# Running context snapshot moved to the scalar engine, with per-head interleaved value and normaliser columns and a smaller head mask

A Trainium2 kernel in raw Bass, reviewed for correctness before it was run.

## The reference

~~~python
import numpy as np
import jax
import jax.numpy as jnp
def _softmax(x, axis=-1):
    return jax.nn.softmax(x, axis=axis)
def _gelu(x):
    return jax.nn.gelu(x, approximate=True)
def _silu(x):
    return jax.nn.silu(x)
def _sigmoid(x):
    return jax.nn.sigmoid(x)
def _layernorm(x, axis=-1, eps=1e-05):
    m = jnp.mean(x, axis=axis, keepdims=True)
    v = jnp.var(x, axis=axis, keepdims=True)
    return (x - m) / jnp.sqrt(v + eps)
def _scatter_add(tgt, idx, src, axis=0):
    return tgt.at[idx].add(src)
def _segment_sum(src, seg, n):
    return jax.ops.segment_sum(src, seg, n)
kernel_name = 'mk_prb_d1_jaxref_r4_421ae0'
def setup_inputs(seed: int=0):
    np.random.seed(seed)
    _w = jnp.asarray
    def _L0_attn_setup():
        import jax, jax.numpy as jnp
        import numpy as np
        D_MODEL = 256
        N_HEADS = 16
        HEAD_DIM = D_MODEL // N_HEADS
        BUCKET = 64
        key = jax.random.key(seed)
        k1, k2, k3 = jax.random.split(key, 3)
        B, T = (4, 1024)
        x = jax.random.normal(k1, (B, T, D_MODEL), dtype=jnp.float32)
        W_qkv = jax.random.normal(k2, (3 * D_MODEL, D_MODEL), dtype=jnp.float32) * D_MODEL ** (-0.5)
        W_out = jax.random.normal(k3, (D_MODEL, D_MODEL), dtype=jnp.float32) * D_MODEL ** (-0.5)
        return {'x': x, 'W_qkv': W_qkv, 'W_out': W_out}
    _L0_attn_in = _L0_attn_setup()
    def _L0_ffn_setup():
        import jax, jax.numpy as jnp
        import numpy as np
        BLOCK = 16
        _GRID = jnp.array([0.0, 0.5, 1.0, 1.5, 2.0, 3.0, 4.0, 6.0], dtype=jnp.float32)
        _MID = jnp.array([0.25, 0.75, 1.25, 1.75, 2.5, 3.5, 5.0], dtype=jnp.float32)
        def fp4_quant_dequant(x):
            shape = x.shape
            xb = x.reshape(shape[:-1] + (shape[-1] // BLOCK, BLOCK))
            scale = jnp.max(jnp.abs(xb), axis=-1, keepdims=True) / 6.0
            scale = jnp.maximum(scale, jnp.float32(1e-12))
            xn = xb / scale
            idx = jnp.searchsorted(_MID, jnp.abs(xn))
            q = _GRID[idx] * jnp.sign(xn) * scale
            return q.reshape(shape)
        def fp4_linear(x, w):
            xq = fp4_quant_dequant(x)
            wq = fp4_quant_dequant(w)
            return jnp.einsum('bsk,nk->bsn', xq, wq)
        key = jax.random.key(seed)
        k1, k2, k3, k4 = jax.random.split(key, 4)
        H, I = (256, 704)
        x = jax.random.normal(k1, (4, 1024, H), dtype=jnp.float32)
        w_gate = jax.random.normal(k2, (I, H), dtype=jnp.float32) * 0.02
        w_up = jax.random.normal(k3, (I, H), dtype=jnp.float32) * 0.02
        w_down = jax.random.normal(k4, (H, I), dtype=jnp.float32) * 0.02
        return {'x': x, 'w_gate': w_gate, 'w_up': w_up, 'w_down': w_down}
    _L0_ffn_in = _L0_ffn_setup()
    _d = {'L0_attn_x': _L0_attn_in['x'], 'L0_attn_W_qkv': _L0_attn_in['W_qkv'], 'L0_attn_W_out': _L0_attn_in['W_out'], 'L0_ffn_w_gate': _L0_ffn_in['w_gate'], 'L0_ffn_w_up': _L0_ffn_in['w_up'], 'L0_ffn_w_down': _L0_ffn_in['w_down']}
    _x0 = _d['L0_attn_x']
    _d['L0_attn_x'] = jax.random.normal(jax.random.fold_in(jax.random.key(seed), 1), (8, 2048, 256), dtype=_x0.dtype)
    del _x0
    return _d
def reference(L0_attn_x, L0_attn_W_qkv, L0_attn_W_out, L0_ffn_w_gate, L0_ffn_w_up, L0_ffn_w_down):
    def _L0_attn_ref(x, W_qkv, W_out):
        import jax, jax.numpy as jnp
        import numpy as np
        D_MODEL = 256
        N_HEADS = 16
        HEAD_DIM = D_MODEL // N_HEADS
        BUCKET = 64
        B, T, _ = x.shape
        qkv = x @ W_qkv.T
        qkv = qkv.reshape(B, T, 3 * N_HEADS, HEAD_DIM).transpose(0, 2, 1, 3)
        q, k, v = jnp.split(qkv, 3, axis=1)
        q = jax.nn.softmax(q, axis=-1) * HEAD_DIM ** (-0.5)
        k = jnp.exp(k)
        n = T // BUCKET
        bucket = lambda t: t.reshape(B, N_HEADS, n, BUCKET, HEAD_DIM)
        b_q, b_k, b_v = (bucket(q), bucket(k), bucket(v))
        b_k_sum = jnp.sum(b_k, axis=-2)
        b_k_cumsum = jnp.cumsum(b_k_sum, axis=-2)
        b_k_cumsum = jnp.pad(b_k_cumsum, ((0, 0), (0, 0), (1, 0), (0, 0)))[:, :, :-1]
        context = jnp.einsum('bhnsd,bhnse->bhnde', b_k, b_v)
        context = jnp.cumsum(context, axis=-3)
        context = jnp.pad(context, ((0, 0), (0, 0), (1, 0), (0, 0), (0, 0)))[:, :, :-1]
        den = jnp.einsum('bhnsd,bhnd->bhns', b_q, b_k_cumsum)
        D_inv = 1.0 / jnp.maximum(den, 1e-06)
        attn = jnp.einsum('bhnsd,bhnde,bhns->bhnse', b_q, context, D_inv)
        xo = attn.reshape(B, N_HEADS, T, HEAD_DIM)
        xo = xo.transpose(0, 2, 1, 3).reshape(B, T, D_MODEL)
        return xo @ W_out.T
    def _L0_ffn_ref(x, w_gate, w_up, w_down):
        import jax, jax.numpy as jnp
        import numpy as np
        BLOCK = 16
        _GRID = jnp.array([0.0, 0.5, 1.0, 1.5, 2.0, 3.0, 4.0, 6.0], dtype=jnp.float32)
        _MID = jnp.array([0.25, 0.75, 1.25, 1.75, 2.5, 3.5, 5.0], dtype=jnp.float32)
        def fp4_quant_dequant(x):
            shape = x.shape
            xb = x.reshape(shape[:-1] + (shape[-1] // BLOCK, BLOCK))
            scale = jnp.max(jnp.abs(xb), axis=-1, keepdims=True) / 6.0
            scale = jnp.maximum(scale, jnp.float32(1e-12))
            xn = xb / scale
            idx = jnp.searchsorted(_MID, jnp.abs(xn))
            q = _GRID[idx] * jnp.sign(xn) * scale
            return q.reshape(shape)
        def fp4_linear(x, w):
            xq = fp4_quant_dequant(x)
            wq = fp4_quant_dequant(w)
            return jnp.einsum('bsk,nk->bsn', xq, wq)
        gate = fp4_linear(x, w_gate)
        y = fp4_linear(x, w_up)
        h = jax.nn.silu(gate) * y
        return fp4_linear(h, w_down)
    x = L0_attn_x
    xn = _layernorm(x, axis=-1)
    x = x + _L0_attn_ref(xn, L0_attn_W_qkv, L0_attn_W_out) + _L0_ffn_ref(xn, L0_ffn_w_gate, L0_ffn_w_up, L0_ffn_w_down)
    return x
_drawn_inputs = setup_inputs
def setup_inputs(seed=0):
    import zlib
    import numpy as np
    out = dict(_drawn_inputs(seed))
    spreads = {}
    factors = {}
    for name, (base, spread) in spreads.items():
        noise = np.random.default_rng([zlib.crc32(name.encode()), seed]).standard_normal(out[name].shape)
        drawn = base * np.exp(spread * noise) if base else spread * noise
        out[name] = jnp.asarray(drawn.astype(out[name].dtype))
    for name, factor in factors.items():
        out[name] = (out[name] * factor).astype(out[name].dtype)
    return out
~~~

## The kernel before

This version passed the check below.

Parts that the change does not touch are left out, as marked.

~~~python
import concourse.bass as bass
from concourse import mybir
from contextlib import ExitStack
def linear_attention_fp4_ffn_block(nc, x, wqkv_t, wout_t, wgate, wup, wdown, out):
    fp32, fp16, bf16, i32, u16 = mybir.dt.float32, mybir.dt.float16, mybir.dt.bfloat16, mybir.dt.int32, mybir.dt.uint16
    ALU = mybir.AluOpType
    ACT = mybir.ActivationFunctionType
    AX = mybir.AxisListType
    ABSMAX = bass.bass_isa.ReduceOp.absmax
    P = 128
    NTOK, D = x.shape
    NT = NTOK // P
    NP = NT // 2
    HEADS, HD = 16, 16
    BUCKET = 64
    SEQ = 2048
    SEQ_TILES = SEQ // BUCKET
    KC = D // P
    HG = 2
    HH = HEADS // (2 * HG)
    VW = HH * HD
    CW = VW + HH
    SW = CW + HH
    F = wgate.shape[0]
    FH = F // 2
    BL = 16
    XB, FB = D // BL, F // BL
    HT = 2 * F // P
    FC = F // P
    FR = F - FC * P
    WR = 8
    WP = F // WR
    XS = 2.0 ** 11
    EPS = 1e-5
    SIX = 1.0 / 6.0
    TINY = 1e-12
    MSQ = float((0.185 * 2.0 ** 22) ** 0.5)
    MROUND = 563.0 * 8192.0 + 4096.0
    SIX_TIE = SIX * (1.0 + 2.5 * 2.0 ** -23)
    TIE = 1.0 - 2.0 ** -22
    UNTIE = 1.0 - 2.5 * 2.0 ** -23
    GRID16 = 1.5 * 2.0 ** 32
    XCH = 8
    STORE_LAG = 3
    LOAD_LEAD = 4
    MATRICES = (("gate", WP, WR * D), ("up", WP, WR * D), ("down", P, KC * F))
    ctx = ExitStack()
    with ctx:
        def sb(name, shape, dt=fp32):
            return ctx.enter_context(nc.sbuf_tensor(name, shape, dt))
        def pb(name):
            return ctx.enter_context(nc.psum_tensor(name, [P, 512], fp32))
        def sem(name):
            return ctx.enter_context(nc.semaphore(name))
# ... lines 55 to 65 left out
        mat_val = [w[:, :, :].rearrange("p c n -> p (c n)") for w in (raw_gate, raw_up, raw_down)]
        mat_mid = [sb(f"{name}_mid", [rows, width]) for name, rows, width in MATRICES]
        mat_mag = [sb(f"{name}_mag", [rows, width], bf16) for name, rows, width in MATRICES]
        q_rows = sb("q_rows", [P, 2, 2, WR * D], fp16)
        q_flat = q_rows[:, :, :, :].rearrange("p m s k -> p (m s k)")
        q_cols = sb("q_cols", [P, KC, 3 * F], fp16)
        wblk = sb("wblk", [P, 3, 4, WR * XB])
        amax = sb("amax", [P, 5])
        gmax = sb("gmax", [P, 5])
        pow2 = sb("pow2", [P, 5])
        wscale = sb("wscale", [P, 5])
        c_q = sb("c_q", [P, 1])
        c_g = sb("c_g", [P, 1])
        c_o = sb("c_o", [P, 1])
        c_d = sb("c_d", [P, 1])
        c_gu = sb("c_gu", [P, 1])
        h_floor = sb("h_floor", [P, 1])
        ident32 = sb("ident32", [P, P])
        ident16 = sb("ident16", [P, P], fp16)
        minus16 = sb("minus16", [P, P], fp16)
        mask = sb("mask", [P, 2, CW])
        zeros16 = sb("zeros16", [P, 2 * HG * CW], fp16)
        neg_half = sb("neg_half", [P, 1])
        var_mul = sb("var_mul", [P, 1])
        var_add = sb("var_add", [P, 1])
        xring = sb("xring", [P, XCH, 2, D])
        scratch = sb("scratch", [P, D], bf16)
        neg_mean = sb("neg_mean", [P, 2, 1])
        squares = sb("squares", [P, 2, 1])
        var_scaled = sb("var_scaled", [P, 2, 1])
        var_eps = sb("var_eps", [P, 2, 1])
        rstd = sb("rstd", [P, 2, 1])
        shift = sb("shift", [P, 2, 1])
        xn = sb("xn", [P, 2, D])
        xnt = sb("xnt", [P, 2, 2, D], fp16)
        qmax = sb("qmax", [P, 2, HEADS])
        qsh = sb("qsh", [P, 2, D])
        qexp = sb("qexp", [P, 2, D])
        qt = sb("qt", [P, 2, D])
        kexp = sb("kexp", [P, 2, D])
        vaug = sb("vaug", [P, 2, HG, 2, 2, CW])
        snap = sb("snap", [P, HG, 2, 2, SW])
        dz = sb("dz", [P, 2 * HG, 2 * HH])
        dmx = sb("dmx", [P, 2 * HG, HH])
        drec = sb("drec", [P, 2 * HG, HH])
        att = sb("att", [P, 2, D])
        att_t = sb("att_t", [P, 2, 2, D], fp16)
        xblk = sb("xblk", [P, 3, XB])
        xs_hi = sb("xs_hi", [P, 2 * XB], bf16)
        xs_lo = sb("xs_lo", [P, 2 * XB], fp16)
        xv = sb("xv", [P, D])
        xw = sb("xw", [P, D], u16)
        xu = sb("xu", [P, D], fp16)
        xq = sb("xq", [P, D], u16)
        xq_s = sb("xq_s", [P, 2, 2, D], fp16)
        xqt = sb("xqt", [P, 2, 2, D], fp16)
        th = sb("th", [P, 2, FH])
        ga = sb("ga", [P, 2, FH])
# ... lines 124 to 136 left out
        unit = [[pb("unit0a"), pb("unit0b")], [pb("unit1a"), pb("unit1b")]]
        ctxp = pb("ctxp")
        nump = pb("nump")
        outp = pb("outp")
# ... lines 141 to 147 left out
        x_out = sem("x_out")
        pool_zero = sem("pool_zero")
        consts = sem("consts")
        minus_ready = sem("minus_ready")
        w_max = sem("w_max")
# ... lines 153 to 174 left out
        qt_done = sem("qt_done")
        ctx_done = sem("ctx_done")
        snap_done = sem("snap_done")
        num_done = sem("num_done")
        att_step = sem("att_step")
        att_tr = sem("att_tr")
        att_split = sem("att_split")
# ... lines 182 to 194 left out
        o_step = sem("o_step")
        x_dram = x.rearrange("(q s n t p) d -> q n s p t d", s=2, t=2, p=BUCKET, n=SEQ_TILES // 2)
        out_dram = out.rearrange("(q s n t p) d -> q n s p t d", s=2, t=2, p=BUCKET, n=SEQ_TILES // 2)
        def after(t, per=1, nth=None):
            nth = per if nth is None else nth
# ... lines 200 to 216 left out
        def _(sp):
            step_rows = WP // (BL // 2)
            for done, dst, src in ((w_in[0], raw_gate, wgate), (w_in[1], raw_up, wup)):
                rows = src.rearrange("(o i p b) k -> o p b i k", i=2, p=step_rows, b=WR // 2)
                for o in range(BL // 2):
                    sp.dma_start(dst[o * step_rows:(o + 1) * step_rows, :, :].rearrange("p (b i) k -> p b i k", i=2),
                                 rows[o]).then_inc(done, 16)
            for done, dst, src in ((w_in[2], raw_down, wdown.rearrange("(c p) k -> p c k", p=P)),
                                   (w_in[3], raw_qkv, wqkv_t.rearrange("(c p) n -> p c n", p=P)),
                                   (w_in[4], raw_out, wout_t.rearrange("(c p) n -> p c n", p=P))):
                sp.dma_start(dst[:, :, :], src).then_inc(done, 16)
            SP_N = SEQ_TILES // 2
            halves = [slice(s * BUCKET, (s + 1) * BUCKET) for s in range(2)]
            def load(q, n):
                i = q * SP_N + n
# ... lines 232 to 299 left out
            for n in range(SP_N - STORE_LAG, SP_N):
                store(last, n)
            sp.wait_ge(x_out, NP * 32)
        @block.gpsimd
        def _(pool):
            nc.gpsimd.memset(ident32[:, :], 0.0).then_inc(pool_zero, 1)
            nc.gpsimd.memset(mask[:, :, :], 1.0).then_inc(pool_zero, 1)
            nc.gpsimd.memset(neg_half[:, :], -0.5).then_inc(pool_zero, 1)
            nc.gpsimd.memset(zeros16[:, :], 0.0).then_inc(pool_zero, 1)
            nc.gpsimd.memset(vaug[:, :, :, :, :, :], 0.0).then_inc(pool_zero, 1)
            nc.gpsimd.memset(var_mul[:, :], 1.0 / D * XS ** -2).then_inc(pool_zero, 1)
            nc.gpsimd.memset(var_add[:, :], EPS * XS ** -2).then_inc(pool_zero, 1)
            pool.wait_ge(pool_zero, 7)
            nc.gpsimd.affine_select(out=ident32[:, :], in_=ident32[:, :], compare_op=ALU.not_equal, fill=1.0,
                                    base=0, pattern=[[-1, P]], channel_multiplier=1).then_inc(pool_zero, 1)
            for i, (cols, pat) in enumerate(((mask[:, :, 0:VW].rearrange("p f (h e) -> p f h e", e=HD), [[-VW, 2], [-HD, HH], [0, HD]]),
                                             (mask[:, :, VW:CW], [[-VW, 2], [-HD, HH]]))):
                nc.gpsimd.affine_select(out=cols, in_=cols, compare_op=ALU.is_ge, fill=0.0, base=0,
                                        pattern=pat, channel_multiplier=1).then_inc(pool_zero, 1)
                pool.wait_ge(pool_zero, 9 + 2 * i)
                nc.gpsimd.affine_select(out=cols, in_=cols, compare_op=ALU.is_ge, fill=0.0, base=HD - 1,
                                        pattern=[[-step, n] for step, n in pat], channel_multiplier=-1).then_inc(pool_zero, 1)
            pool.wait_ge(pool_zero, 12)
            nc.gpsimd.tensor_copy(ident16[:, :], ident32[:, :]).then_inc(consts, 1)
            for s in range(2):
                pool.wait_ge(consts, 1 + s)
                nc.gpsimd.memset(vaug[s * BUCKET:(s + 1) * BUCKET, :, :, :, s, VW:CW], 1.0).then_inc(consts, 1)
            pool.wait_ge(consts, 3)
            nc.gpsimd.tensor_tensor(minus16[:, :], zeros16[:, 0:P], ident16[:, :], ALU.subtract).then_inc(minus_ready, 1)
            for g in range(HG):
                for s in range(2):
                    nc.gpsimd.tensor_copy(snap[:, g, s, :, CW:SW], mask[:, :, VW:CW]).then_inc(consts, 1)
            pool.wait_ge(w_max, 6)
            nc.gpsimd.partition_all_reduce(gmax[:, :], amax[:, :], P, ABSMAX).then_inc(consts, 1)
            def rstd_of(t, par):
                if not is_tile(t):
                    return
                pool.wait_ge(squares_done, after(t))
                if begun(t - 2):
                    pool.wait_ge(xn_done, after(t - 2))
                nc.gpsimd.tensor_tensor(var_scaled[:, par, :], squares[:, par, :], var_mul[:, :], ALU.mult)\
                    .then_inc(rstd_step, 1)
                pool.wait_ge(rstd_step, after(t, 4, 1))
                nc.gpsimd.tensor_tensor(var_eps[:, par, :], var_scaled[:, par, :], var_add[:, :], ALU.add)\
                    .then_inc(rstd_step, 1)
                pool.wait_ge(rstd_step, after(t, 4, 2))
                nc.gpsimd.tensor_tensor(rstd[:, par, :], var_eps[:, par, :], neg_half[:, :], ALU.pow)\
                    .then_inc(rstd_step, 1)
                pool.wait_ge(rstd_step, after(t, 4, 3))
                pool.wait_ge(mean_done, after(t))
                nc.gpsimd.tensor_tensor(shift[:, par, :], neg_mean[:, par, :], rstd[:, par, :], ALU.mult)\
                    .then_inc(rstd_step, 1)
            def step(n, d):
# ... lines 353 to 355 left out
            step(-2, 1)
            for n, (w, dst) in enumerate(((raw_qkv, w_qkv), (raw_out, w_out))):
                pool.wait_ge(proj_hi, 2 * n + 2)
                nc.gpsimd.tensor_tensor(dst[:, 1, :, :], w[:, :, :], dst[:, 0, :, :], ALU.subtract).then_inc(proj_lo, 1)
            for n in range(2):
                if n == 0:
                    step(-1, 0)
                pool.wait_ge(mat_hi[n], 1)
                nc.gpsimd.tensor_tensor(q_rows[0:WP, n, 1, :].rearrange("p (x b i) -> p x b i", i=2, b=XB),
                                        mat_mid[n][:, :].rearrange("p (x i b) -> p x b i", i=2, b=XB),
                                        q_rows[0:WP, n, 0, :].rearrange("p (x b i) -> p x b i", i=2, b=XB),
                                        ALU.subtract).then_inc(mat_lo[n], 1)
            step(-1, 1)
            for n in range(0, 2):
                for d in range(2):
                    step(n, d)
            with pool.Fori(2, NP - 2) as n:
                for d in range(2):
                    step(n, d)
# ... lines 375 to 378 left out
        def _(act):
            def magic_w(m):
                act.wait_ge(mat_step[m], 5)
                nc.scalar.activation(mat_mag[m][:, :], mat_val[m], ACT.Square, scale=MSQ).then_inc(mat_magic[m], 1)
            def high_rows(m):
                act.wait_ge(mat_step[m], 9)
                nc.scalar.activation(q_rows[0:WP, m, 0, :].rearrange("p (x b i) -> p x b i", i=2, b=XB),
                                     mat_mid[m][:, :].rearrange("p (x i b) -> p x b i", i=2, b=XB), ACT.Copy).then_inc(mat_hi[m], 1)
            def copy_rows(m):
                for part in range(2):
                    for c in range(KC):
                        i = m * 4 + part * 2 + c
                        act.wait_ge(prep_tr, i + 1)
                        src = prep_banks[i % 4][:, :].bitcast(fp16)[:, 0:F]
                        nc.scalar.activation((w_gate, w_up)[m][:, part, c, :].rearrange("k (p r) -> k r p", r=WR),
                                             src.rearrange("k (r p) -> k r p", r=WR), ACT.Copy).then_inc(prep_ev, 1)
            def mean_waits(n, d):
                t = 2 * n + d
                if not is_tile(t):
                    return
                act.wait_ge(x_in, (n + d // 2 + 1) * 32)
                if begun(t - 1):
                    act.wait_ge(squares_done, after(t - 1))
                if begun(t - 2):
                    act.wait_ge(rstd_step, after(t - 2, 4))
            def mean_of(n, d):
                t = 2 * n + d
                if not is_tile(t):
                    return
                nc.scalar.activation(scratch[:, :], xring[:, (n + d // 2) % XCH, d % 2, :], ACT.Copy, scale=-1.0 / D,
                                     accum_out=neg_mean[:, d % 2, :]).then_inc(mean_done, 1)
            def squares_wait(t):
                if not is_tile(t):
                    return
                act.wait_ge(mean_done, after(t))
            def squares_of(n, d):
                t = 2 * n + d
# ... lines 416 to 420 left out
            def normalise_waits(t):
                if not is_tile(t):
                    return
                act.wait_ge(rstd_step, after(t, 4))
                if begun(t - 2):
                    act.wait_ge(xnt_tr, after(t - 2))
                if begun(t - 2):
                    act.wait_ge(xq_step, after(t - 2, 8, 6))
            def normalise(n, d):
                if not is_tile(2 * n + d):
                    return
                nc.scalar.activation(xn[:, d % 2, :], xring[:, (n + d // 2) % XCH, d % 2, :], ACT.Identity,
                                     bias=shift[:, d % 2, :], scale=rstd[:, d % 2, :]).then_inc(xn_done, 1)
            def split_xnt(t, par, part):
                if not is_tile(t):
                    return
                act.wait_ge((xnt_tr, xnt_less)[part], after(t))
                if part == 0 and begun(t - 2):
                    act.wait_ge(qkv_done, after(t - 2))
                nc.scalar.activation(xnt[:, par, part, :], tr32, ACT.Copy).then_inc(xnt_split, 1)
            def exp_k(t, par):
                if not is_tile(t):
                    return
                kv = unit[par][0]
                act.wait_ge(qkv_done, after(t))
                act.wait_ge(ctx_done, 1 + after(t - 2))
                nc.scalar.activation(kexp[:, par, :], kv[:, 0:D], ACT.Exp, scale=c_q[:, :]).then_inc(kv_done, 1)
                for s in range(2):
                    rows = slice(s * BUCKET, (s + 1) * BUCKET)
                    nc.scalar.activation(vaug[rows, par, :, :, s, 0:VW].rearrange("p g f e -> p (g f) e"),
                                         kv[rows, D:2 * D].rearrange("p (o e) -> p o e", e=VW), ACT.Copy,
                                         scale=2.0 ** -19).then_inc(kv_done, 1)
            def exp_q(t, par):
                if not is_tile(t):
                    return
                act.wait_ge(q_shift, after(t))
                if begun(t - 2):
                    act.wait_ge(qt_tr, after(t - 2))
                nc.scalar.activation(qexp[:, par, :], qsh[:, par, :], ACT.Exp, scale=c_q[:, :]).then_inc(q_exp, 1)
            def copy_qt(t, par):
                if not is_tile(t):
                    return
                act.wait_ge(qt_tr, after(t))
                if begun(t - 2):
                    act.wait_ge(num_done, after(t - 2))
                nc.scalar.activation(qt[:, par, :], tr32, ACT.Copy).then_inc(qt_done, 1)
            def split_att(t, par, part):
                if not is_tile(t):
                    return
                act.wait_ge((att_tr, att_less)[part], after(t))
                if part == 0 and begun(t - 2):
                    act.wait_ge(proj_done, after(t - 2))
                nc.scalar.activation(att_t[:, par, part, :], tr32, ACT.Copy).then_inc(att_split, 1)
            def tanh_gate(t, half, par):
                if not is_tile(t):
                    return
                act.wait_ge(gu_done, after(t, 2, half + 1))
                if begun(t - 1):
                    act.wait_ge(ga_done, after(t - 1, 2, half + 1))
                nc.scalar.activation(th[:, half, :], unit[(par + half) % 2][0][:, 0:FH], ACT.Tanh, scale=c_g[:, :])\
                    .then_inc(tanh_done, 1)
            def step(n, d):
                k, par, odd = 2 * n + d, d, 1 - d
                split_att(k - 1, odd, 0)
                exp_k(k + 1, odd)
                split_att(k - 1, odd, 1)
                exp_q(k + 1, odd)
                tanh_gate(k, 0, par)
                split_xnt(k + 2, par, 0)
                normalise_waits(k + 3)
                mean_waits(n, d + 4)
                split_xnt(k + 2, par, 1)
                tanh_gate(k, 1, par)
                normalise(n, d + 3)
                mean_of(n, d + 4)
                squares_wait(k + 4)
                copy_qt(k + 1, odd)
                squares_of(n, d + 4)
            magic_w(0)
            magic_w(1)
            step(-2, 0)
            step(-2, 1)
            for n, (w, dst) in enumerate(((raw_qkv, w_qkv), (raw_out, w_out))):
                act.wait_ge(factors, 8)
                nc.scalar.activation(dst[:, 0, :, :], w[:, :, :], ACT.Copy, scale=wscale[:, n:n + 1]).then_inc(proj_hi, 1)
                nc.scalar.activation(w[:, :, :], w[:, :, :], ACT.Copy, scale=wscale[:, n:n + 1]).then_inc(proj_hi, 1)
            step(-1, 0)
            high_rows(0)
            magic_w(2)
            copy_rows(0)
            high_rows(1)
            act.wait_ge(factors, 11)
            step(-1, 1)
            copy_rows(1)
            for i, (dst, parts) in enumerate(((w_down_cat[:, 0:4, :], P), (w_down_cat[:, 4:8, :], P),
                                              (w_down_cat[:, 8:11, :], P), (w_down_lo[:, 0:4, :], P),
                                              (w_down_lo[:, 4:5, :], P), (w_down_lo[0:FR, 5:6, :], FR))):
                act.wait_ge(prep_tr, 8 + i + 1)
                src = prep_banks[i % 4][:, :].bitcast(fp16)[0:parts, 0:dst.shape[1] * D]
                nc.scalar.activation(dst, src.rearrange("k (m n) -> k m n", n=D), ACT.Copy).then_inc(prep_ev, 1)
            for n in range(0, 2):
                for d in range(2):
                    step(n, d)
            with act.Fori(2, NP - 2) as n:
                for d in range(2):
                    step(n, d)
# ... lines 527 to 530 left out
        def _(dve):
            def each(m, ap):
                return ap.rearrange("p (r j b) -> p r j b", j=BL, b=(XB, XB, FB)[m])
            def per_block(m, i):
                _, rows, width = MATRICES[m]
                return wblk[0:rows, m, i, 0:width // BL]
            def spread(m, i):
                _, rows, width = MATRICES[m]
                nb = (XB, XB, FB)[m]
                return per_block(m, i).rearrange("p (r o b) -> p r o b", o=1, b=nb)\
                    .broadcast_to([rows, width // BL // nb, BL, nb])
            def block_max_w(m):
                nb = (XB, XB, FB)[m]
# ... lines 544 to 575 left out
            def max_q(t, par):
                if not is_tile(t):
                    return
                dve.wait_ge(qkv_done, after(t))
                nc.vector.tensor_reduce(qmax[:, par, :], unit[par][1][:, 0:D].rearrange("p (h e) -> p h e", e=HD),
                                        AX.X, ALU.max).then_inc(q_max, 1)
            def shift_q(t, par):
                if not is_tile(t):
                    return
                dve.wait_ge(q_max, after(t))
                if begun(t - 2):
                    dve.wait_ge(q_exp, after(t - 2))
                nc.vector.tensor_tensor(qsh[:, par, :].rearrange("p (h e) -> p h e", e=HD),
                                        unit[par][1][:, 0:D].rearrange("p (h e) -> p h e", e=HD),
                                        qmax[:, par, :].rearrange("p (h o) -> p h o", o=1)
                                        .broadcast_to([P, HEADS, HD]), ALU.subtract).then_inc(q_shift, 1)
            def snapshot(t):
                if not is_tile(t):
                    return
                dve.wait_ge(ctx_done, 1 + after(t - 1))
                if begun(t - 1):
                    dve.wait_ge(num_done, after(t - 1))
                sums = ctxp[:, 0:2 * HG * CW].rearrange("p (i o c) -> p i o c", o=1, c=CW).broadcast_to([P, 2 * HG, 2, CW])
                nc.vector.tensor_tensor(snap[:, :, :, :, 0:CW].rearrange("p g s f c -> p (g s) f c"), sums,
                                        mask[:, :, :].rearrange("p (o f) c -> p o f c", o=1)
                                        .broadcast_to([P, 2 * HG, 2, CW]), ALU.mult).then_inc(snap_done, 1)
            def attention(t, par, part):
                if not is_tile(t):
                    return
                num = nump[:, 0:2 * HG * SW].rearrange("p (i c) -> p i c", c=SW)
                if part == 0:
                    dve.wait_ge(num_done, after(t))
                    if begun(t - 1):
                        dve.wait_ge(att_step, after(t - 1, 4))
                    nc.vector.tensor_copy(dz[:, :, :], num[:, :, VW:SW]).then_inc(att_step, 1)
                if part == 1:
                    dve.wait_ge(att_step, after(t, 4, 1))
                    nc.vector.scalar_tensor_tensor(dmx[:, :, :], dz[:, :, HH:2 * HH], 4e-6, dz[:, :, 0:HH], ALU.mult,
                                                   ALU.max).then_inc(att_step, 1)
                if part == 2:
                    dve.wait_ge(att_step, after(t, 4, 2))
                    nc.vector.reciprocal(drec[:, :, :], dmx[:, :, :]).then_inc(att_step, 1)
                if part == 3:
                    dve.wait_ge(att_step, after(t, 4, 3))
                    if begun(t - 2):
                        dve.wait_ge(att_tr, after(t - 2))
                    nc.vector.tensor_tensor(att[:, par, :].rearrange("p (i h e) -> p i h e", h=HH, e=HD),
                                            num[:, :, 0:VW].rearrange("p i (h e) -> p i h e", e=HD),
                                            drec[:, :, :].rearrange("p i (h o) -> p i h o", o=1)
                                            .broadcast_to([P, 2 * HG, HH, HD]), ALU.mult).then_inc(att_step, 1)
            def gate_h(t, half, par):
                if not is_tile(t):
                    return
                dve.wait_ge(tanh_done, after(t, 2, half + 1))
                if begun(t - 1):
                    dve.wait_ge(h_done, after(t - 1, 2, half + 1))
                nc.vector.scalar_tensor_tensor(ga[:, half, :], th[:, half, :], 1.0,
                                               unit[(par + half) % 2][0][:, 0:FH], ALU.add, ALU.mult)\
                    .then_inc(ga_done, 1)
            def times_up(t, half, par):
                if not is_tile(t):
                    return
                dve.wait_ge(ga_done, after(t, 2, half + 1))
# ... lines 639 to 688 left out
            def over_scales_h(t, par):
# ... lines 690 to 692 left out
                if begun(t - 1):
                    dve.wait_ge(hq_step, after(t - 1, 14, 9))
                rows = lambda ap: ap.rearrange("p (o b i) -> p o b i", b=FB, i=2)
                nc.vector.tensor_tensor(rows(hv[:, :]), rows(h[:, par, :]), pairs_of(hblk[:, 2, :]), ALU.mult)\
                    .then_inc(hq_step, 1)
            def over_scales_x(t, par):
# ... lines 699 to 740 left out
            def scale_h(t, par, part):
                if not is_tile(t):
                    return
                rows = lambda ap: ap.rearrange("p (o c) -> p o c", c=2 * FB)
                dve.wait_ge(hq_step, after(t, 14, 12))
                if begun(t - 2):
                    dve.wait_ge(hqt_done[par], turned(t - 2, par))
                nc.vector.tensor_tensor(rows(hq_s[:, par, part * F:(part + 1) * F]), rows(hq[:, :].bitcast(fp16)),
                                        over_pairs((hs_hi, hs_lo)[part][:, :]), ALU.mult).then_inc(hq_step, 1)
            def scale_x(t, par):
                if not is_tile(t):
                    return
                rows = lambda ap: ap.rearrange("p (o c) -> p o c", c=2 * XB)
                dve.wait_ge(xq_round, after(t, 3))
                dve.wait_ge(xq_step, after(t, 8, 5))
                if begun(t - 2):
                    dve.wait_ge(xqt_done[par], turned(t - 2, par))
                nc.vector.tensor_tensor(rows(xq_s[:, par, 0, :]), rows(xq[:, :].bitcast(fp16)), over_pairs(xs_hi[:, :]), ALU.mult)\
                    .then_inc(xq_step, 1)
                nc.vector.tensor_tensor(rows(xq_s[:, par, 1, :]), rows(xq[:, :].bitcast(fp16)), over_pairs(xs_lo[:, :]), ALU.mult)\
                    .then_inc(xq_step, 1)
            def row_factor(t, par):
# ... lines 763 to 788 left out
            def step(n, d):
# ... lines 790 to 798 left out
                round_h(k - 1, 0)
                over_scales_x(k + 2, par)
                round_h(k - 1, 1)
                add_up(n, d - 3, 1)
                round_h(k - 1, 2)
                gate_h(k, 0, par)
                row_factor(k - 1, odd)
                round_x(k + 2, 0)
                times_up(k, 0, par)
                round_x(k + 2, 1)
                attention(k, par, 0)
                scale_h(k - 1, odd, 0)
                scale_h(k - 1, odd, 1)
                round_x(k + 2, 2)
                attention(k, par, 1)
                snapshot(k + 1)
                attention(k, par, 2)
                gate_h(k, 1, par)
                attention(k, par, 3)
                times_up(k, 1, par)
            nc.vector.memset(amax[:, :], 0.0).then_inc(w_max, 1)
            block_max_w(0)
            block_max_w(1)
            for i in range(3):
                scales_w(0, i)
                scales_w(1, i)
            over_scales_w(0)
            over_scales_w(1)
            dve.wait_ge(w_max, 1)
            dve.wait_ge(w_in[3], 16)
            nc.vector.tensor_reduce(amax[:, 0:1], raw_qkv[:, :, :].rearrange("p c n -> p (c n)"), AX.X, ALU.max,
# ... lines 830 to 838 left out
            for i in range(3):
                scales_w(2, i)
            dve.wait_ge(consts, 8)
            nc.vector.tensor_scalar(gmax[:, :], gmax[:, :], 2.0 ** -40, None, ALU.max).then_inc(factors, 1)
            dve.wait_ge(factors, 1)
# ... lines 844 to 869 left out
            down = [mat_mid[2][:, c * F:(c + 1) * F].rearrange("p (o i b) -> p o b i", i=2, b=FB) for c in range(KC)]
            cols = lambda c, i: q_cols[:, c, i * F:(i + 1) * F].rearrange("p (o b i) -> p o b i", i=2, b=FB)
            for i in range(2):
                for c in range(KC):
                    nc.vector.tensor_copy(cols(c, i), down[c]).then_inc(mat_hi[2], 1)
            dve.wait_ge(mat_hi[2], KC)
            for c in range(KC):
                nc.vector.tensor_tensor(cols(c, 2), down[c], cols(c, 0), ALU.subtract).then_inc(mat_lo[2], 1)
            dve.wait_ge(factors, 11)
            for n in range(0, 2):
# ... lines 880 to 888 left out
        def _(pe):
            pe.wait_ge(consts, 7)
            pe.wait_ge(minus_ready, 1)
            def clear_context():
                nc.tensor.matmul(ctxp[:, 0:2 * HG * CW], zeros16[:, 0:P], zeros16[:, :], start=True, stop=True,
                                 skip_group_check=True).then_inc(ctx_done, 1)
            def three_passes(outs, stat_hi, stat_lo, hi, lo, first, last):
                for o, m in zip(outs, hi):
# ... lines 897 to 933 left out
                last.then_inc(qkv_done, 1)
            def transpose_q(t, par):
                if not is_tile(t):
                    return
                pe.wait_ge(q_exp, after(t))
                pe.wait_ge(xnt_split, after(t + 1, 2))
                if begun(t - 2):
                    pe.wait_ge(att_split, after(t - 2, 2))
                for c in range(KC):
                    last = nc.tensor.transpose(tr32[:, c * P:(c + 1) * P], qexp[:, par, c * P:(c + 1) * P],
                                               ident32[:, :])
                last.then_inc(qt_tr, 1)
            def bucket(t, par, clears):
                if not is_tile(t):
                    return
                pe.wait_ge(snap_done, after(t))
                pe.wait_ge(qt_done, after(t))
                if begun(t - 1):
                    pe.wait_ge(att_step, after(t - 1, 4))
                for g in range(HG):
                    for s in range(2):
                        rows = slice(s * BUCKET, (s + 1) * BUCKET)
                        last = nc.tensor.matmul(nump[rows, g * 2 * SW:(g + 1) * 2 * SW],
                                                qt[:, par, g * P + s * BUCKET:g * P + (s + 1) * BUCKET],
                                                snap[:, g, s, :, :].rearrange("p f c -> p (f c)"), start=True, stop=True)
                last.then_inc(num_done, 1)
                if clears:
                    clear_context()
                    return
                pe.wait_ge(kv_done, after(t, 3))
                for g in range(HG):
                    for f in range(2):
                        last = nc.tensor.matmul(ctxp[f * VW:(f + 1) * VW, g * 2 * CW:(g + 1) * 2 * CW],
                                                kexp[:, par, g * P + f * VW:g * P + (f + 1) * VW],
                                                vaug[:, par, g, f, :, :].rearrange("p s c -> p (s c)"),
                                                start=False, stop=False, skip_group_check=True)
                last.then_inc(ctx_done, 1)
            def transpose_att(t, par):
                if not is_tile(t):
                    return
                pe.wait_ge(att_step, after(t, 4))
                pe.wait_ge(qt_done, after(t + 1))
                for c in range(KC):
# ... lines 977 to 985 left out
            def gate_up(t, half, par, chunks=range(KC)):
# ... lines 987 to 993 left out
                elif 0 in chunks:
                    pe.wait_ge(q_shift, after(t + 1))
                    pe.wait_ge(kv_done, after(t + 1, 3))
                cols = slice(half * FH, (half + 1) * FH)
                for c in chunks:
                    hi, lo = ((w_gate[:, s, c, cols], w_up[:, s, c, cols]) for s in range(2))
                    last = three_passes((gate[:, 0:FH], up[:, 0:FH]), xqt[:, par, 0, c * P:(c + 1) * P],
                                        xqt[:, par, 1, c * P:(c + 1) * P], hi, lo, c == 0, c == KC - 1)
# ... lines 1002 to 1089 left out
def kernel(L0_attn_x, L0_attn_W_qkv, L0_attn_W_out, L0_ffn_w_gate, L0_ffn_w_up, L0_ffn_w_down):
# ... lines 1091 to 1093 left out
    B, T, D = L0_attn_x.shape
    BL = 16
# ... lines 1096 to 1110 left out
    args = [nc.dram_tensor(name, a.shape, mybir.dt.float32, kind="ExternalInput").ap() for name, a in arrays.items()]
    out = nc.dram_tensor("out", (B * T, D), mybir.dt.float32, kind="ExternalOutput").ap()
# ... lines 1113 to 1116 left out
~~~

## The change

The change takes the per-tile snapshot of the accumulated context off the vector engine and gives it to the scalar engine. Each head's normaliser column now sits beside its 16 value columns, in groups of `HE = 17`, so one head is one contiguous column range. The full-width mask multiply becomes eight scaled copies per tile, one per head and partition half, with a `[P, 2, HH]` mask column as the per-partition scale. The vector step loses its largest masking operation, and the mask and `dz` buffers shrink.

~~~diff
--- before.py
+++ after.py
@@ -18,9 +18,10 @@
     KC = D // P
     HG = 2
     HH = HEADS // (2 * HG)
     VW = HH * HD
-    CW = VW + HH
+    HE = HD + 1
+    CW = HH * HE
     SW = CW + HH
     F = wgate.shape[0]
     FH = F // 2
     BL = 16
@@ -82,9 +83,9 @@
         h_floor = sb("h_floor", [P, 1])
         ident32 = sb("ident32", [P, P])
         ident16 = sb("ident16", [P, P], fp16)
         minus16 = sb("minus16", [P, P], fp16)
-        mask = sb("mask", [P, 2, CW])
+        mask = sb("mask", [P, 2, HH])
         zeros16 = sb("zeros16", [P, 2 * HG * CW], fp16)
         neg_half = sb("neg_half", [P, 1])
         var_mul = sb("var_mul", [P, 1])
         var_add = sb("var_add", [P, 1])
@@ -104,9 +105,9 @@
         qt = sb("qt", [P, 2, D])
         kexp = sb("kexp", [P, 2, D])
         vaug = sb("vaug", [P, 2, HG, 2, 2, CW])
         snap = sb("snap", [P, HG, 2, 2, SW])
-        dz = sb("dz", [P, 2 * HG, 2 * HH])
+        dz = sb("dz", [P, 2 * HG, HH])
         dmx = sb("dmx", [P, 2 * HG, HH])
         drec = sb("drec", [P, 2 * HG, HH])
         att = sb("att", [P, 2, D])
         att_t = sb("att_t", [P, 2, 2, D], fp16)
@@ -311,25 +312,23 @@
             nc.gpsimd.memset(var_add[:, :], EPS * XS ** -2).then_inc(pool_zero, 1)
             pool.wait_ge(pool_zero, 7)
             nc.gpsimd.affine_select(out=ident32[:, :], in_=ident32[:, :], compare_op=ALU.not_equal, fill=1.0,
                                     base=0, pattern=[[-1, P]], channel_multiplier=1).then_inc(pool_zero, 1)
-            for i, (cols, pat) in enumerate(((mask[:, :, 0:VW].rearrange("p f (h e) -> p f h e", e=HD), [[-VW, 2], [-HD, HH], [0, HD]]),
-                                             (mask[:, :, VW:CW], [[-VW, 2], [-HD, HH]]))):
-                nc.gpsimd.affine_select(out=cols, in_=cols, compare_op=ALU.is_ge, fill=0.0, base=0,
-                                        pattern=pat, channel_multiplier=1).then_inc(pool_zero, 1)
-                pool.wait_ge(pool_zero, 9 + 2 * i)
-                nc.gpsimd.affine_select(out=cols, in_=cols, compare_op=ALU.is_ge, fill=0.0, base=HD - 1,
-                                        pattern=[[-step, n] for step, n in pat], channel_multiplier=-1).then_inc(pool_zero, 1)
-            pool.wait_ge(pool_zero, 12)
+            nc.gpsimd.affine_select(out=mask[:, :, :], in_=mask[:, :, :], compare_op=ALU.is_ge, fill=0.0, base=0,
+                                    pattern=[[-VW, 2], [-HD, HH]], channel_multiplier=1).then_inc(pool_zero, 1)
+            pool.wait_ge(pool_zero, 9)
+            nc.gpsimd.affine_select(out=mask[:, :, :], in_=mask[:, :, :], compare_op=ALU.is_ge, fill=0.0, base=HD - 1,
+                                    pattern=[[VW, 2], [HD, HH]], channel_multiplier=-1).then_inc(pool_zero, 1)
+            pool.wait_ge(pool_zero, 10)
             nc.gpsimd.tensor_copy(ident16[:, :], ident32[:, :]).then_inc(consts, 1)
             for s in range(2):
                 pool.wait_ge(consts, 1 + s)
-                nc.gpsimd.memset(vaug[s * BUCKET:(s + 1) * BUCKET, :, :, :, s, VW:CW], 1.0).then_inc(consts, 1)
+                nc.gpsimd.memset(vaug[s * BUCKET:(s + 1) * BUCKET, :, :, :, s, HD:CW:HE], 1.0).then_inc(consts, 1)
             pool.wait_ge(consts, 3)
             nc.gpsimd.tensor_tensor(minus16[:, :], zeros16[:, 0:P], ident16[:, :], ALU.subtract).then_inc(minus_ready, 1)
             for g in range(HG):
                 for s in range(2):
-                    nc.gpsimd.tensor_copy(snap[:, g, s, :, CW:SW], mask[:, :, VW:CW]).then_inc(consts, 1)
+                    nc.gpsimd.tensor_copy(snap[:, g, s, :, CW:SW], mask[:, :, :]).then_inc(consts, 1)
             pool.wait_ge(w_max, 6)
             nc.gpsimd.partition_all_reduce(gmax[:, :], amax[:, :], P, ABSMAX).then_inc(consts, 1)
             def rstd_of(t, par):
                 if not is_tile(t):
@@ -446,10 +445,10 @@
                 act.wait_ge(ctx_done, 1 + after(t - 2))
                 nc.scalar.activation(kexp[:, par, :], kv[:, 0:D], ACT.Exp, scale=c_q[:, :]).then_inc(kv_done, 1)
                 for s in range(2):
                     rows = slice(s * BUCKET, (s + 1) * BUCKET)
-                    nc.scalar.activation(vaug[rows, par, :, :, s, 0:VW].rearrange("p g f e -> p (g f) e"),
-                                         kv[rows, D:2 * D].rearrange("p (o e) -> p o e", e=VW), ACT.Copy,
+                    nc.scalar.activation(vaug[rows, par, :, :, s, :].rearrange("p g f (h e) -> p (g f) h e", e=HE)[:, :, :, 0:HD],
+                                         kv[rows, D:2 * D].rearrange("p (o h e) -> p o h e", h=HH, e=HD), ACT.Copy,
                                          scale=2.0 ** -19).then_inc(kv_done, 1)
             def exp_q(t, par):
                 if not is_tile(t):
                     return
@@ -478,8 +477,22 @@
                 if begun(t - 1):
                     act.wait_ge(ga_done, after(t - 1, 2, half + 1))
                 nc.scalar.activation(th[:, half, :], unit[(par + half) % 2][0][:, 0:FH], ACT.Tanh, scale=c_g[:, :])\
                     .then_inc(tanh_done, 1)
+            def snapshot(t):
+                if not is_tile(t):
+                    return
+                act.wait_ge(ctx_done, 1 + after(t - 1))
+                if begun(t - 1):
+                    act.wait_ge(num_done, after(t - 1))
+                for f in range(2):
+                    rows = slice(f * VW, (f + 1) * VW)
+                    sums = ctxp[rows, 0:2 * HG * CW].rearrange("p (i c) -> p i c", c=CW)
+                    kept = snap[rows, :, :, f, :].rearrange("p g s c -> p (g s) c")
+                    for h in range(HH):
+                        cols = slice(h * HE, (h + 1) * HE)
+                        nc.scalar.activation(kept[:, :, cols], sums[:, :, cols], ACT.Copy, scale=mask[rows, f, h:h + 1])\
+                            .then_inc(snap_done, 1)
             def step(n, d):
                 k, par, odd = 2 * n + d, d, 1 - d
                 split_att(k - 1, odd, 0)
                 exp_k(k + 1, odd)
@@ -495,8 +508,9 @@
                 mean_of(n, d + 4)
                 squares_wait(k + 4)
                 copy_qt(k + 1, odd)
                 squares_of(n, d + 4)
+                snapshot(k + 1)
             magic_w(0)
             magic_w(1)
             step(-2, 0)
             step(-2, 1)
@@ -588,30 +602,20 @@
                 nc.vector.tensor_tensor(qsh[:, par, :].rearrange("p (h e) -> p h e", e=HD),
                                         unit[par][1][:, 0:D].rearrange("p (h e) -> p h e", e=HD),
                                         qmax[:, par, :].rearrange("p (h o) -> p h o", o=1)
                                         .broadcast_to([P, HEADS, HD]), ALU.subtract).then_inc(q_shift, 1)
-            def snapshot(t):
-                if not is_tile(t):
-                    return
-                dve.wait_ge(ctx_done, 1 + after(t - 1))
-                if begun(t - 1):
-                    dve.wait_ge(num_done, after(t - 1))
-                sums = ctxp[:, 0:2 * HG * CW].rearrange("p (i o c) -> p i o c", o=1, c=CW).broadcast_to([P, 2 * HG, 2, CW])
-                nc.vector.tensor_tensor(snap[:, :, :, :, 0:CW].rearrange("p g s f c -> p (g s) f c"), sums,
-                                        mask[:, :, :].rearrange("p (o f) c -> p o f c", o=1)
-                                        .broadcast_to([P, 2 * HG, 2, CW]), ALU.mult).then_inc(snap_done, 1)
             def attention(t, par, part):
                 if not is_tile(t):
                     return
                 num = nump[:, 0:2 * HG * SW].rearrange("p (i c) -> p i c", c=SW)
                 if part == 0:
                     dve.wait_ge(num_done, after(t))
                     if begun(t - 1):
                         dve.wait_ge(att_step, after(t - 1, 4))
-                    nc.vector.tensor_copy(dz[:, :, :], num[:, :, VW:SW]).then_inc(att_step, 1)
+                    nc.vector.tensor_copy(dz[:, :, :], num[:, :, CW:SW]).then_inc(att_step, 1)
                 if part == 1:
                     dve.wait_ge(att_step, after(t, 4, 1))
-                    nc.vector.scalar_tensor_tensor(dmx[:, :, :], dz[:, :, HH:2 * HH], 4e-6, dz[:, :, 0:HH], ALU.mult,
+                    nc.vector.scalar_tensor_tensor(dmx[:, :, :], dz[:, :, :], 4e-6, num[:, :, HD:CW:HE], ALU.mult,
                                                    ALU.max).then_inc(att_step, 1)
                 if part == 2:
                     dve.wait_ge(att_step, after(t, 4, 2))
                     nc.vector.reciprocal(drec[:, :, :], dmx[:, :, :]).then_inc(att_step, 1)
@@ -619,9 +623,9 @@
                     dve.wait_ge(att_step, after(t, 4, 3))
                     if begun(t - 2):
                         dve.wait_ge(att_tr, after(t - 2))
                     nc.vector.tensor_tensor(att[:, par, :].rearrange("p (i h e) -> p i h e", h=HH, e=HD),
-                                            num[:, :, 0:VW].rearrange("p i (h e) -> p i h e", e=HD),
+                                            num[:, :, 0:CW].rearrange("p i (h e) -> p i h e", e=HE)[:, :, :, 0:HD],
                                             drec[:, :, :].rearrange("p i (h o) -> p i h o", o=1)
                                             .broadcast_to([P, 2 * HG, HH, HD]), ALU.mult).then_inc(att_step, 1)
             def gate_h(t, half, par):
                 if not is_tile(t):
@@ -810,9 +814,8 @@
                 scale_h(k - 1, odd, 0)
                 scale_h(k - 1, odd, 1)
                 round_x(k + 2, 2)
                 attention(k, par, 1)
-                snapshot(k + 1)
                 attention(k, par, 2)
                 gate_h(k, 1, par)
                 attention(k, par, 3)
                 times_up(k, 1, par)
@@ -945,9 +948,9 @@
                 last.then_inc(qt_tr, 1)
             def bucket(t, par, clears):
                 if not is_tile(t):
                     return
-                pe.wait_ge(snap_done, after(t))
+                pe.wait_ge(snap_done, after(t, 2 * HH))
                 pe.wait_ge(qt_done, after(t))
                 if begun(t - 1):
                     pe.wait_ge(att_step, after(t - 1, 4))
                 for g in range(HG):
~~~

## The check

The check is the build for the chip, then a run in the instruction-level simulator with its race detector on. The run must end, and the outputs must be finite and agree with the reference within bounds. The ways it can end:

A. it passes
B. a data race: two accesses to the same memory (SBUF, PSUM or DRAM) that nothing orders, a PSUM bank conflict among them
C. a semaphore race: a wait that different increments can meet, or an increment or clear that is not ordered with a wait and can change what the wait sees
D. deadlock or hang: instructions wait on each other for ever, whether the build finds the cycle, the simulator stops, or the run times out
E. NaN or inf turns up in an output or on the way
F. wrong values: finite, but they differ from the reference by more than the check allows
G. a read of memory that was never written or still holds another tile's data, or an access out of bounds
H. the build refuses the kernel: no space, an operand or instruction that the hardware rules do not allow, or a check of the builder such as low-precision accumulation
I. the chip stops the program with an error

## The review, before the run

**Sizes.** `HH = 4`, `HD = 16`, `VW = 64`. `CW = 4 * 17 = 68` and `SW = 72` are unchanged, so PSUM column ranges and matmul widths stay the same. `HD:CW:HE` selects 16, 33, 50, 67, which is one normaliser per head.

**Mask.** The two selects keep `0 <= p - 64f - 16h <= 15`. Seven memsets, the identity select and two mask selects give `pool_zero` = 10, matching the new wait. `consts` still reaches 7 before PE starts and 8 after the all-reduce. The scalar engine reads `mask` only after `ctx_done`, and PE waits for `consts` 7 before any matmul, so that read is ordered.

**vaug.** The ones go into the strided columns after the zeroing memset. `exp_k` writes `[:, :, :, 0:HD]` of each 17-group and leaves the ones alone. Input and output are both 64 x 4 x 4 x 16.

**Semaphores.** `snapshot` issues 2 x 4 = 8 increments of `snap_done`. `bucket` waits for `after(t, 2 * HH)`, so the counts agree on every trip, about 1024 in total for 128 tiles.

**ctxp.** The scalar engine reads it after `ctx_done` of tile t-1. PE writes it again in `bucket(t)` only after all eight increments. There is no bank conflict.

**snap reuse.** `act.wait_ge(num_done, after(t - 1))` holds the overwrite until PE has read the previous snapshot.

**nump and dz.** `attention` part 1 now reads `nump` directly. PE waits for `att_step` 4 of tile t-1 before rewriting it. That instruction has one PSUM input and one SBUF input.

**Deadlock.** At the end of step k the scalar engine waits for `bucket(k)`. That needs `qt(k)`, `kv(k)` and `snap(k)` from earlier scalar steps and `att_step(k-1)` from the vector engine. `snapshot(0)` needs only the initial `clear_context`. The vector engine's old `snapshot(0)` appears to have preceded its down-weight preparation, so the clear should come early. The PE prologue is not shown, so a small doubt remains.

**Operands.** `ACT.Copy` with a `[P, 1]` scale is already used with `wscale`. All starts are at partition 0 or 64.

**Coverage of `snap`: the least trusted place.** The old vector operation wrote all 128 partitions of `snap[:, :, :, :, 0:CW]` for both values of `f`. Multiplying by a zero mask put explicit zeros in the half that does not belong to `f`.

The new code uses `rows = slice(f * VW, (f + 1) * VW)` and `kept = snap[rows, :, :, f, :]`. For `f = 0` it writes only partitions 0–63, and for `f = 1` only 64–127. Partitions 64–127 of the `f = 0` columns 0–67, and 0–63 of the `f = 1` columns, have no writer.

The seven Pool memsets cover `ident32`, `mask`, `neg_half`, `zeros16`, `vaug`, `var_mul` and `var_add`, not `snap`. The `tensor_copy` from `mask` fills only `CW:SW`. The old kernel needed no clear, and the diff adds none.

`bucket` still contracts over everything: `snap[:, g, s, :, :].rearrange("p f c -> p (f c)")` is a 128-partition moving operand. The omitted half meets real, positive `qt` rows of the other four heads in the group. The structural zeros are therefore required for the result.

In the simulator the unwritten bytes are NaN, so in the first `bucket(0)` every value and normaliser column of `nump` sums in NaN. From there it goes through `att` to the output. The scalar engine's zero scale does not help, because it is never applied to those rows. The root is a read of never-written SBUF. Since the simulator expresses that as a NaN fill, NaN is the likelier first report. One zeroing memset of `snap`, ordered before the first snapshot, would suffice, because later tiles never dirty those rows.

Chances: A 3%, B 2%, C 1%, D 3%, E 56%, F 3%, G 30%, H 1%, I 1%.

Forecast: E

## The result

The version read memory that it had not written, or went out of bounds.

~~~text
RuntimeError: Attempt to read data for sbuf tensor snap (id: 60) accessed memory that's partially uninitialized
~~~

## The repair

A later version passed the same check. Against the failing version:

~~~diff
--- before.py
+++ after.py
@@ -304,27 +304,28 @@
         @block.gpsimd
         def _(pool):
             nc.gpsimd.memset(ident32[:, :], 0.0).then_inc(pool_zero, 1)
             nc.gpsimd.memset(mask[:, :, :], 1.0).then_inc(pool_zero, 1)
             nc.gpsimd.memset(neg_half[:, :], -0.5).then_inc(pool_zero, 1)
             nc.gpsimd.memset(zeros16[:, :], 0.0).then_inc(pool_zero, 1)
             nc.gpsimd.memset(vaug[:, :, :, :, :, :], 0.0).then_inc(pool_zero, 1)
             nc.gpsimd.memset(var_mul[:, :], 1.0 / D * XS ** -2).then_inc(pool_zero, 1)
             nc.gpsimd.memset(var_add[:, :], EPS * XS ** -2).then_inc(pool_zero, 1)
-            pool.wait_ge(pool_zero, 7)
+            nc.gpsimd.memset(snap[:, :, :, :, :], 0.0).then_inc(pool_zero, 1)
+            pool.wait_ge(pool_zero, 8)
             nc.gpsimd.affine_select(out=ident32[:, :], in_=ident32[:, :], compare_op=ALU.not_equal, fill=1.0,
                                     base=0, pattern=[[-1, P]], channel_multiplier=1).then_inc(pool_zero, 1)
             nc.gpsimd.affine_select(out=mask[:, :, :], in_=mask[:, :, :], compare_op=ALU.is_ge, fill=0.0, base=0,
                                     pattern=[[-VW, 2], [-HD, HH]], channel_multiplier=1).then_inc(pool_zero, 1)
-            pool.wait_ge(pool_zero, 9)
+            pool.wait_ge(pool_zero, 10)
             nc.gpsimd.affine_select(out=mask[:, :, :], in_=mask[:, :, :], compare_op=ALU.is_ge, fill=0.0, base=HD - 1,
                                     pattern=[[VW, 2], [HD, HH]], channel_multiplier=-1).then_inc(pool_zero, 1)
-            pool.wait_ge(pool_zero, 10)
+            pool.wait_ge(pool_zero, 11)
             nc.gpsimd.tensor_copy(ident16[:, :], ident32[:, :]).then_inc(consts, 1)
             for s in range(2):
                 pool.wait_ge(consts, 1 + s)
                 nc.gpsimd.memset(vaug[s * BUCKET:(s + 1) * BUCKET, :, :, :, s, HD:CW:HE], 1.0).then_inc(consts, 1)
             pool.wait_ge(consts, 3)
             nc.gpsimd.tensor_tensor(minus16[:, :], zeros16[:, 0:P], ident16[:, :], ALU.subtract).then_inc(minus_ready, 1)
             for g in range(HG):
                 for s in range(2):
                     nc.gpsimd.tensor_copy(snap[:, g, s, :, CW:SW], mask[:, :, :]).then_inc(consts, 1)
~~~

## Which parts matter

Each of these was run through the same check:

- only the part of the repair at lines 313 to 313 (from `pool.wait_ge(pool_zero, 7)`) of the failing version: failed with a data race ("RaceCondition: Single-core race (core 0) / READ(mask) without proper synchronization with prior op WRITE(mask) which is Pool instruction #15, but this READ is only synchronized with Pool instructions through #14. / Prior Instruction I-1927 :  PL TensorScalarAffineSelect out=[dt.float32@mask_set:[[8, 128], [1, 8]]] in=[R[Pool_zero], dt.float32@mask_set:[[8, 128], [1, 8]]] base=0 pattern=[[-64, 2], [-16, 4]] channel_multiplier=1 compare_op=AluOpType.is_ge fill_value=nan  update:S[pool_zero]++1")
- only the part of the repair at lines 318 to 321 (from `pool.wait_ge(pool_zero, 9)`) of the failing version: deadlocked ("DeadlockException: Deadlock detected! / simulate(): machine quiescent with 30 timeline(s) still parked — deadlock: /   core 0 I-1928: parked on SemWait { wait: SyncWait { sync_type: semaphore, id: 107, ant_name: Some("pool_zero"), wait_mode: sem_ge_imm, wait_value: Some(10), wait_reg: None }, receive_overhead_ns: 35 }")

## Why

**The fault.** The new `snapshot` writes only part of what the old one wrote. The old vector operation had `snap[:, :, :, :, 0:CW]` as output, so it wrote all 128 partitions for both values of `f`, and the zero entries of the mask put zeros where `f` does not own the rows. The new loop uses `rows = slice(f * VW, (f + 1) * VW)` and `kept = snap[rows, :, :, f, :]`. With `VW = 64`, `f = 0` writes partitions 0–63 and `f = 1` writes 64–127.

Columns 0–67 on the other 64 partitions of each `f` have no writer in the lines shown. The Pool `tensor_copy` fills only `CW:SW`, columns 68–71, and none of the seven Pool memsets names `snap`.

**How the message arises.** `bucket` gives PE the moving operand `snap[:, g, s, :, :].rearrange("p f c -> p (f c)")`. That is 128 x 144 = 18432 elements, of which 2 x 64 x 68 = 8704 were never written and 9728 were. This fits "partially uninitialized" for `snap`. Every `bucket` matmul into `nump` reads such an operand, so the first one already does. The repair leaves the waits in `bucket` as they are; they order the writes that exist, and no write exists for these rows. The message names the tensor but not the reading instruction or the tile.

**What removes it.** The line `nc.gpsimd.memset(snap[:, :, :, :, :], 0.0).then_inc(pool_zero, 1)` is the cure. Zero is the value the computation needs there: each group of 128 `qt` rows holds eight heads, and the columns of one `f` must receive nothing from the other four. The scalar engine writes only its own rows and Pool only `CW:SW`, so these zeros hold for every later tile. The memset does not merely silence the check.

It is also ordered. The `pool.wait_ge(pool_zero, 8)` puts it before the copies into `snap`. PE starts after `pe.wait_ge(consts, 7)`, and the scalar engine's snapshot follows `ctx_done` from PE.

**The renumbered waits.** The later waits have no bearing on `snap` by themselves. They follow from the extra increment, and the two partial runs show the coupling.

- Memset and wait 8 alone: eight memsets and the `ident32` select give 9, so the old `pool.wait_ge(pool_zero, 9)` passes without the first mask select. The second mask select then reads `mask` unordered. The tool reports this race, and the prior write it prints, with `pattern=[[-64, 2], [-16, 4]]` and `channel_multiplier=1`, is that first select.
- Waits 10 and 11 alone: seven memsets, the `ident32` select and the first mask select give 9. In code order the wait for 10 comes next, and the second mask select, whose increment would be the tenth, stands after it in the same Pool stream. Pool waits for its own later instruction. The message shows `pool_zero` with `wait_value: Some(10)`.

**Not settled.** The first partial run stopped at the race, so it does not show the `snap` message gone by itself; only the full repair does. A memset with an ordering other than `pool_zero` was not run. Whether NaN would have reached the output, had the read been allowed, was not run.

## On a chip

Yes, it would do harm: the code lets PE sum real `qt` values against bytes of `snap` the kernel never wrote, so each head's numerator and normaliser would depend on whatever SBUF held before, and would be right only by luck, for instance if those bytes happened to be zero. This rests on the code; nothing shown says what SBUF holds at the start of a kernel, and no chip run is shown.

## The review in hindsight

The review found the fault. The deciding step was comparing the rows written by `kept = snap[rows, :, :, f, :]` with the full 128-partition operand in `bucket`, then checking that neither the seven memsets nor the `CW:SW` copies cover the gap.

It chose another letter. The step that went wrong is "Since the simulator expresses that as a NaN fill, NaN is the likelier first report." It leaned on the read being let through, though it gave G 30%. Its own chain puts the read of `snap` first and NaN in `nump` only after it, so any check on the read itself must speak earlier. It had already written "The root is a read of never-written SBUF", which is what case G describes. The code alone could not show how the checker reports such a read.

The proposed cure, "One zeroing memset of `snap`, ordered before the first snapshot, would suffice", is right about the memory but silent about counts. The partial run shows that the memset tied to `pool_zero`, without raising the later waits, ends in a race on `mask`.

## What to carry to other kernels

When a masked full-width multiply is replaced by writes of only the useful blocks, list which partitions and columns each reader takes and find a writer for every one; the zeros the mask used to write need a new source. If the reader contracts over all partitions, those zeros are part of the result and not padding. When a setup instruction that increments a counted semaphore is added, recount every wait on that semaphore along with it, on whichever engine it stands: the runs above show a race when the waits lag behind and a deadlock when they run ahead.
